# A change to a kernel

A Trainium2 kernel in raw Bass. Each change is traced through the code before it is run; then its result is given, and at the end why.

## The inputs

From the reference program:

~~~python
kernel_name = 'mk_perceiver_d1_seqx_r4_9e3074'
~~~

The reference program's inputs, by name, type and shape:

~~~text
x: float32 [4, 256, 256]
ctx_512: float32 [4, 4096, 128]
L0_xattn_Wq: float32 [256, 256]
L0_xattn_Wkv: float32 [512, 128]
L0_xattn_Wo: float32 [256, 256]
L0_attn_in_proj_w: float32 [1024, 256]
L0_attn_conv_w: float32 [512, 1, 4]
L0_attn_conv_b: float32 [512]
L0_attn_x_proj_w: float32 [48, 512]
L0_attn_dt_proj_w: float32 [512, 16]
L0_attn_dt_proj_b: float32 [512]
L0_attn_A_log: float32 [512, 16]
L0_attn_D: float32 [512]
L0_attn_out_proj_w: float32 [256, 512]
L0_ffn_w_gate: float32 [1024, 256]
L0_ffn_w_up: float32 [1024, 256]
L0_ffn_w_down: float32 [256, 1024]
~~~

## The kernel

This version passes the check below. Parts that the changes do not touch are left out, as marked.

~~~python
from contextlib import ExitStack
import concourse.bass as bass
from concourse import mybir
F32 = mybir.dt.float32
BF16 = mybir.dt.bfloat16
ALU = mybir.AluOpType
ACT = mybir.ActivationFunctionType
AX_X = mybir.AxisListType.X
P = 128
B = 4
NQ = 256
NK = 4096
D = 256
DL = 128
NH = 16
DH = D // NH
QT = NQ // P
DT = D // P
KT = NK // P
NC = NK // 512
HG = P // DH
HT = NH // HG
STEPS = KT // 4
UNITS = QT * NC
LEAD = 6
PARTS_K = (0, 0, 0, 1, 1, 2)
PARTS_Q = (0, 1, 2, 0, 1, 0)
SROWS = len(PARTS_K) * DH
MROWS = SROWS + 2
VW = DH + 1
K_ON_POOL = (0, 1, 2, 3, 12, 13, 14, 15)
RING = 4
EPS = 1e-5
SPACING = 3.6
E = 2 * D
ET = E // P
NS = 16
NX = 3 * NS
FI = 1024
FT = FI // P
ROUND = 1.5 * 2.0 ** 23
NLN = 3
VSTEPS = 132
NWEIGHTS = 11
LOADS = 2 * len(PARTS_K) * 16
def _timetable():
    banks, jobs = {}, {}
    def bank(h, s, *use):
        banks.setdefault((h, s), []).append(use)
    def job(h, s, *what):
        jobs.setdefault((h, s), []).append(what)
# ... lines 52 to 63 left out
    for i, at in enumerate([(1, 2), (1, 4), (1, 6), (1, 7)]):
        bank(*at, "in", i)
    at = iter([(1, 3), (1, 5), (1, 4), (1, 6), (1, 7), (2, 0), (2, 1), (2, 2)])
# ... lines 67 to 79 left out
    for n in range(NS):
        T = 34 + int(SPACING * n)
# ... lines 82 to 103 left out
    for t, at in enumerate((((13, 4), (13, 4), (13, 6), (13, 7), (13, 5), (14, 0), (14, 1), (14, 2), (14, 3), (14, 5), (14, 7)),
                            ((14, 0), (14, 4), (14, 2), (14, 7), (14, 6), (15, 0), (15, 1), (15, 2), (15, 3), (15, 5), (15, 7)))):
# ... lines 106 to 119 left out
BANKS, JOBS = _timetable()
MIXER = ("in", "xproj", "dt", "mixout", "xqT", "gate", "up", "hT", "down")
MIXER_JOBS = ("take_residual", "tap", "silu", "softplus_nabs", "softplus_exp", "softplus_u", "softplus_ln",
              "softplus_sum", "start_y", "decay", "state", "gate_y", "x_scale", "quantise_x", "h_max",
              "h_scale", "quantise_h")
SETUP, AFTER = "setup", "after"
def beside(h, s):
    return BANKS.get((h, s), []) + JOBS.get((h, s), [])
def _order(table, keep=lambda what: True):
    return [what for h in range(NH) for s in range(STEPS) for what in table.get((h, s), ()) if keep(what)]
K_FIRST = [(0, c) for c in range(NC)] + [(1, c) for c in range(3)]
def k_unit(h):
    return (1, h + 3, 0) if h < 5 else (0, h - 5, 1) if h < 13 else (1, h - 13, 1)
def v_unit(h):
    return (1, h, 0) if h < NC else (0, h - NC, 1)
USES_FIRST = [("sums",), ("xnT", "att"), ("q", 0), ("q", 1)]
for _i in range(len(K_FIRST)):
    USES_FIRST += [("K", _i)] + ([("V", _i)] if _i < NC else [])
USES_FIRST += [("max", NH - 1)]
USES = _order(BANKS)
USES_LAST = [("proj", 0, 0), ("proj", 0, 1), ("xnT", "mix")] + _order(BANKS, lambda u: u[0] in MIXER)
LAST = [("proj", 0, 0), ("proj", 0, 1)]
for _h in range(NH):
    for _s in range(STEPS):
        LAST += [_w for _w in beside(_h, _s) if _w[0] in MIXER + MIXER_JOBS or "mix" in _w or "ffn" in _w]
NF, NU = len(USES_FIRST), len(USES)
assert NF % 2 == 0 and NU % 2 == 0
IN_FIRST = {u: i + 1 for i, u in enumerate(USES_FIRST)}
IN_ROUND = {u: i + 1 for i, u in enumerate(USES)}
IN_LAST = {u: i + 1 for i, u in enumerate(USES_LAST)}
def is_(b, part):
    return isinstance(b, str) and b == part
def bank_uses(b):
    return IN_ROUND if not isinstance(b, str) else IN_FIRST if b == SETUP else IN_LAST
def nth_use(b, use):
    if isinstance(b, str):
        i = IN_FIRST[use] if b == SETUP else IN_LAST[use]
        return (i - 1) % 2, (0 if b == SETUP else (NF + B * NU) // 2) + (i + 1) // 2
    i = IN_ROUND[use]
    return (i - 1) % 2, b * (NU // 2) + (NF // 2 + (i + 1) // 2)
def nth(b, per, n, first=0):
    if isinstance(b, str):
        return n if b == SETUP else B * per + first + n
    return b * per + (first + n)
def build(nc, x, ctxT, wqT, wkT, wvT, woR, winT, conv_w, conv_b, xprojT, dtwT, dtb, A_log, Dw, woutT,
          wgT, wuT, wdT, ident, out):
    es = ExitStack()
    with es:
        def sb(name, shape, dt=F32):
            return es.enter_context(nc.sbuf_tensor(name, shape, dt))
        def sem(name):
            return es.enter_context(nc.semaphore(name))
        def flat(t):
            return t[:, :, :].rearrange("p a b -> p (a b)")
        wq_s = sb("wq_s", [P, DT, D])
        wk_s = sb("wk_s", [DL, D])
# ... lines 176 to 183 left out
        id_f = sb("id_f", [P, P])
        id_b = sb("id_b", [P, P], BF16)
        wg_q = sb("wg_q", [P, DT, FI], BF16)
        wu_q = sb("wu_q", [P, DT, FI], BF16)
        wd_q = sb("wd_q", [P, FT, D], BF16)
        wsum = sb("wsum", [P, 3])
        wmean = sb("wmean", [P, 3])
        winv = sb("winv", [P, 3])
        gscale = sb("gscale", [P, 1])
# ... lines 193 to 197 left out
        xnT = sb("xnT", [P, DT, NQ])
# ... lines 199 to 205 left out
        kpart = sb("kpart", [P, 3, HT, NK], BF16)
        krest = sb("krest", [P, 512])
        ctx_c = sb("ctx_c", [DL, 2, 512])
        v_all = sb("v_all", [P, NH, KT, VW])
        kp = sb("kp", [P, RING, NK], BF16)
# ... lines 211 to 214 left out
        ones_f = oT[:, 0, 0:P]
        mx = sb("mx", [P, 2, QT, NC])
        negm = sb("negm", [P, QT])
# ... lines 218 to 227 left out
        u_s = sb("u_s", [P, ET, NQ])
# ... lines 229 to 244 left out
        u_b = flat(u_s).bitcast(BF16)
        f_qT = u_b[:, 0:DT * NQ].rearrange("p (a b) -> p a b", a=DT)
        f_q = u_b[:, DT * NQ:DT * NQ + QT * D].rearrange("p (a b) -> p a b", a=QT)
        d_b = flat(delta).bitcast(BF16)
        f_hq = d_b[:, 0:FI]
        f_hT = d_b[:, FI:2 * FI].rearrange("p (a b) -> p a b", a=FT)
        f_relu = flat(hs)
        f_sq = flat(dA)
        f_h = flat(dBu)
        raw = [kpart[:, i, 0, :].bitcast(F32) for i in range(3)]
        ps_s = es.enter_context(nc.psum_tensor("ps_s", [P, 2, 512], F32))
        ps_m = es.enter_context(nc.psum_tensor("ps_m", [P, 3, 512], F32))
        ps_o = es.enter_context(nc.psum_tensor("ps_o", [P, 512], F32))
        misc = [es.enter_context(nc.psum_tensor(f"misc{k}", [P, 512], F32)) for k in range(2)]
        misc_b = [m[:, :].bitcast(BF16) for m in misc]
        bcd = nc.dram_tensor("bc_scratch", [2 * NS, NQ], F32, kind="Internal").ap()
        s_w = sem("weights_loaded")
        s_raw = sem("ffn_weights_loaded")
        s_cst = sem("ones_set")
        s_tot = sem("weight_sums_ready")
        s_alog = sem("exp_a_log_ready")
        s_x = sem("x_loaded")
        s_taken = sem("residual_taken")
        s_win = sem("in_proj_loaded")
        s_dtw = sem("dt_proj_loaded")
        s_ctx = {"K": sem("ctx_for_k_loaded"), "V": sem("ctx_for_v_loaded")}
        s_slot = [sem(f"head_slot{i}_loaded") for i in range(RING)]
        s_wo = [sem("wo_even_loaded"), sem("wo_odd_loaded")]
        s_xfull = [sem("misc_bank0_filled"), sem("misc_bank1_filled")]
        s_xfree = [sem("misc_bank0_read"), sem("misc_bank1_read")]
        s_v = sem("vector_step")
        s_var = {k: sem(f"variance_{k}") for k in ("att", "mix", "ffn")}
        s_ln = {k: sem(f"log_variance_{k}") for k in ("att", "mix", "ffn")}
        s_rstd = {k: sem(f"rstd_{k}") for k in ("att", "mix", "ffn")}
        s_xn = {k: sem(f"normalised_{k}") for k in ("att", "mix", "ffn")}
        s_kr = sem("k_less_hi_on_pool_ready")
        s_kmid = sem("k_mid_ready")
        s_klo = sem("k_lo_ready")
# ... lines 283 to 314 left out
        def fill_wait(eng, b, use):
            k, n = nth_use(b, use)
            if not isinstance(n, int) or n > 1:
                eng.wait_ge(s_xfree[k], n - 1)
        def full_wait(eng, b, use):
            k, n = nth_use(b, use)
            eng.wait_ge(s_xfull[k], n)
        def free_wait(eng, b, use):
            k, n = nth_use(b, use)
            eng.wait_ge(s_xfree[k], n)
        def slot_loads(b, h):
            return nth(b, NH // RING * LOADS, (h // RING + 1) * LOADS)
        block = es.enter_context(nc.Block())
        @block.sync
        def _(sp):
            def load_head(h, which=range(len(PARTS_K))):
                slot, t, r = h % RING, (h % NH) // HG, (h % HG) * DH
                for i in which:
                    rows = slice(i * DH, (i + 1) * DH)
                    sp.dma_start(kp[rows, slot, :], kpart[r:r + DH, PARTS_K[i], t, :]).then_inc(s_slot[slot], 16)
                    sp.dma_start(qp[rows, slot, :], qpart[r:r + DH, PARTS_Q[i], t, :]).then_inc(s_slot[slot], 16)
            def load_ctx(batch, kind, c):
                src = ctxT[0:1] if isinstance(batch, int) else ctxT[bass.ds(batch, 1)]
                sp.dma_start(ctx_c[:, "KV".index(kind), :],
                             src[:, :, c * 512:(c + 1) * 512].rearrange("a p n -> (a p) n")).then_inc(s_ctx[kind], 16)
            def load_wo(h):
                sp.dma_start(wo_s[:, (h + 1) % 2, :], woR[h % NH]).then_inc(s_wo[(h + 1) % 2], 16)
            def load_bc(n, which="BC"):
                for k, s_k in enumerate((s_B, s_C)):
                    if "BC"[k] in which:
                        row = bcd[k * NS + n:k * NS + n + 1, :]
                        sp.dma_start(bc[:, n % 2, k, :], row.broadcast_to([P, NQ])).then_inc(s_k[n % 2], 16)
            def rows_of(t):
                return t.rearrange("a (t p) d -> p (a t) d", p=P)
            def mixer_side(b, what, dst):
# ... lines 350 to 352 left out
                if what == ("dt", 0):
                    free_wait(sp, b, ("xproj",))
                    sp.dma_start(bcd, dbc[NS:NX, :]).then_inc(s_bcw, 16)
                if what == ("dt", 1):
# ... lines 357 to 366 left out
                if what == ("down", QT - 1):
                    free_wait(sp, b, ("down", QT - 1))
                    sp.dma_start(rows_of(dst), x2[:, :, :]).then_inc(s_out, 16)
            sp.sem_inc(s_out, 16)
            sp.dma_start(x_next[:, :, :], rows_of(x[0:1])).then_inc(s_x, 16)
            for dst, src in ((id_f, ident), (wq_s, wqT), (wk_s, wkT), (wv_s, wvT), (cw_s, conv_w),
                             (cb_s, conv_b), (xp_s, xprojT), (dtb_s, dtb), (a_s, A_log),
                             (d_s, Dw), (wout_s, woutT)):
                sp.dma_start(dst[:, :] if len(dst.shape) == 2 else dst[:, :, :], src).then_inc(s_w, 16)
            for i, src in enumerate((wgT, wuT, wdT)):
                sp.dma_start(raw[i], src).then_inc(s_raw, 16)
            load_wo(NH - 1)
            load_ctx(0, "K", 0)
            load_ctx(0, "V", 0)
            for i in range(len(K_FIRST)):
                full_wait(sp, SETUP, ("K", i))
                load_ctx(0, "K", K_FIRST[i + 1][1] if i + 1 < len(K_FIRST) else k_unit(0)[1])
                if i < NC:
                    full_wait(sp, SETUP, ("V", i))
                    load_ctx(0, "V", (i + 1) % NC)
            sp.wait_ge(s_klo, NC)
            sp.wait_ge(s_q, QT)
            for h in range(RING - 1):
                load_head(h)
            with sp.Fori(0, B) as b:
                following = sp.snap((b + 1) % B)
                before = sp.snap((b + (B - 1)) % B)
                for h in range(NH):
                    free_wait(sp, b, ("proj", max(h - 1, 0), 1))
                    load_wo(h)
                    for s in range(STEPS):
                        if s == 0:
                            sp.wait_ge(s_s, nth(b, 2 * NH * STEPS, 2 * h * STEPS + 1))
                            sp.sem_inc(s_gap, 1)
                            if h + RING - 1 == HG:
                                sp.wait_ge(s_klo, nth(b, NH, 5, len(K_FIRST)))
                                sp.sem_inc(s_gap, 1)
                            if h + RING - 1 == NH:
                                sp.wait_ge(s_klo, nth(b, NH, 13, len(K_FIRST)))
                                sp.sem_inc(s_gap, 1)
                                sp.wait_ge(s_q, nth(b, QT, QT, QT))
# ... lines 408 to 410 left out
                        for what in beside(h, s):
                            if what[0] in ("K", "V"):
                                unit = k_unit if what[0] == "K" else v_unit
                                _, c, later = unit((h + 1) % NH)
                                full_wait(sp, b, what)
                                load_ctx(following if later or h + 1 == NH else b, what[0], c)
                            if what == ("norm_stats", "mix"):
# ... lines 418 to 424 left out
        def _(pe):
            mm = nc.tensor.matmul
            def transpose_rows(src, ident_t, dst):
                for d in range(DT):
                    for t in range(QT):
                        last = nc.tensor.transpose(dst[:, d * NQ + t * P:d * NQ + (t + 1) * P],
                                                   src[:, t, d * P:(d + 1) * P], ident_t[:, :])
                return last
            def pass1(b, U):
                h, u = U // UNITS, U % UNITS
                slot = h % RING
                if u == 0:
                    pe.wait_ge(s_slot[slot], slot_loads(b, h))
                if not is_(b, SETUP) and U < UNITS + LEAD + 3:
                    pe.wait_ge(s_red, nth(b, NH * UNITS, UNITS + LEAD))
                elif not is_(b, SETUP) or U >= 3:
                    pe.wait_ge(s_red, nth(b, NH * UNITS, U - 2))
                t, c = u // NC, u % NC
                mm(ps_m[:, U % 3, :], qp[0:SROWS, slot, t * P:(t + 1) * P], kp[0:SROWS, slot, c * 512:(c + 1) * 512],
                   start=True, stop=True).then_inc(s_m, 1)
            def pass2(b, h, s, half):
                slot, i = h % RING, 2 * (h * STEPS + s) + half
                if s == 0 and half == 0:
                    if h:
                        free_wait(pe, b, ("max", h - 1))
                    else:
                        pe.wait_ge(s_xfree[1], b * (NU // 2) + NF // 2)
                if i != 1:
                    pe.wait_ge(s_exp, nth(b, 2 * NH * STEPS, max(i - 1, 0), 1))
                for j in range(2):
                    k = 4 * s + 2 * half + j
# ... lines 456 to 458 left out
            def pv(b, T):
                h, s = (T - 1) // STEPS % NH, (T - 1) % STEPS
                pe.wait_ge(s_exp, nth(b, 2 * NH * STEPS, 2 * T, 1))
                if s == 0:
                    pe.wait_ge(s_oT, nth(b, NH, h + 1))
                for j in range(4):
                    last = mm(ps_o[32 * j:32 * j + VW, 0:NQ], v_all[:, h, 4 * s + j, :],
                              prob[:, s % 2, j * NQ:(j + 1) * NQ], start=(s == 0), stop=(s == STEPS - 1))
                last.then_inc(s_pv, 1)
            def fill(b, use):
                kind, k = use[0], nth_use(b, use)[0]
                ps_x, px_b = misc[k], misc_b[k]
                if kind == "sums":
                    mm(ps_x[:, 0:3], ones_f[:, :], wsum[:, 0:3], start=True, stop=True).then_inc(s_xfull[k], 1)
                    return
                if kind == "K":
                    t = K_FIRST[use[1]][0] if is_(b, SETUP) else k_unit(use[1])[0]
                    pe.wait_ge(s_ctx["K"], nth(b, 16 * NH, 16 * (use[1] + 1), 16 * len(K_FIRST)))
                    fill_wait(pe, b, use)
                    last = mm(ps_x[:, :], wk_s[:, t * P:(t + 1) * P], ctx_c[:, 0, :], start=True, stop=True)
                if kind == "V":
                    t = 0 if is_(b, SETUP) else v_unit(use[1])[0]
                    pe.wait_ge(s_ctx["V"], nth(b, 16 * NH, 16 * (use[1] + 1), 16 * NC))
                    fill_wait(pe, b, use)
                    for j in range(4):
                        last = mm(ps_x[:, j * P:(j + 1) * P], ctx_c[:, 1, j * P:(j + 1) * P],
                                  wv_s[:, t * P:(t + 1) * P], start=True, stop=True)
                if kind == "max":
                    pe.wait_ge(s_mrow, 1 if is_(b, SETUP) else nth(b, NH, use[1] + 2))
                    fill_wait(pe, b, use)
                    for t in range(QT):
                        last = nc.tensor.transpose(px_b[0:MROWS, t * P:(t + 1) * P], mrow[:, t, :], id_b[:, :])
                if kind == "proj":
                    h, t = use[1], use[2]
                    if t == 0:
                        pe.wait_ge(s_oT, nth(b, NH, h + 1))
                        pe.wait_ge(s_wo[h % 2], nth(b, NH // 2 * 16, (h // 2 + 1) * 16))
                    fill_wait(pe, b, use)
                    last = mm(ps_x[:, 0:D + 1], oT[:, h % 2, t * P:(t + 1) * P], wo_s[:, h % 2, :], start=True, stop=True)
                if kind == "xnT":
                    pe.wait_ge(s_xn[use[1]], nth(b, 1, 1, use[1] == "att"))
                    fill_wait(pe, b, use)
                    last = transpose_rows(xn, id_f, ps_x)
                if kind == "q":
                    free_wait(pe, b, ("xnT", "att"))
                    fill_wait(pe, b, use)
                    for d in range(DT):
                        last = mm(ps_x[:, 0:NQ], wq_s[:, d, use[1] * P:(use[1] + 1) * P], xnT[:, d, :],
                                  start=(d == 0), stop=(d == DT - 1))
                if kind == "in":
                    if use[1] == 0:
                        pe.wait_ge(s_win, nth(b, 16, 16))
                        free_wait(pe, b, ("xnT", "mix"))
                    fill_wait(pe, b, use)
                    for j in range(2):
                        e = 2 * use[1] + j
# ... lines 515 to 530 left out
                if kind == "mixout":
                    t = use[1]
                    if t == 0:
                        pe.wait_ge(s_yz, nth(b, 1, 1))
                    fill_wait(pe, b, use)
                    for e in range(ET):
                        last = mm(ps_x[:, 0:D], y_s[:, e, t * P:(t + 1) * P], wout_s[:, e, :],
                                  start=(e == 0), stop=(e == ET - 1))
                if kind == "xqT":
                    pe.wait_ge(s_q8, nth(b, 1, 1))
                    fill_wait(pe, b, use)
                    last = transpose_rows(f_q, id_b, px_b)
                if kind in ("gate", "up"):
                    w, t, c = (wg_q if kind == "gate" else wu_q), use[1], use[2]
                    if kind == "gate" and t == 0 and c == 0:
                        free_wait(pe, b, ("xqT",))
                    fill_wait(pe, b, use)
                    for d in range(DT):
                        last = mm(ps_x[:, :], f_qT[:, d, t * P:(t + 1) * P], w[:, d, c * 512:(c + 1) * 512],
                                  start=(d == 0), stop=(d == DT - 1))
                if kind == "hT":
                    pe.wait_ge(s_hq, nth(b, 2 * QT, 2 * use[1] + 2))
                    fill_wait(pe, b, use)
                    for i in range(FT):
                        last = nc.tensor.transpose(px_b[:, i * P:(i + 1) * P], f_hq[:, i * P:(i + 1) * P], id_b[:, :])
                if kind == "down":
                    free_wait(pe, b, ("hT", use[1]))
                    fill_wait(pe, b, use)
                    for i in range(FT):
                        last = mm(ps_x[:, 0:D], f_hT[:, i, :], wd_q[:, i, :], start=(i == 0), stop=(i == FT - 1))
                last.then_inc(s_xfull[k], 1)
            pe.wait_ge(s_w, 16 * NWEIGHTS)
            pe.wait_ge(s_cst, 1)
            pe.wait_ge(s_tot, 1)
            for use in USES_FIRST[:-1]:
                fill(SETUP, use)
            pe.wait_ge(s_exp, 1)
            for j in range(4):
                mm(ps_o[32 * j:32 * j + VW, 0:NQ], v_all[:, NH - 1, j, :], prob[:, 1, j * NQ:(j + 1) * NQ],
                   start=True, stop=False)
            for U in range(UNITS):
                pass1(SETUP, U)
            fill(SETUP, ("max", NH - 1))
            for U in range(UNITS, UNITS + LEAD):
                pass1(SETUP, U)
            with pe.Fori(0, B) as b:
                for h in range(NH):
                    for s in range(STEPS):
                        T = h * STEPS + s
                        pass1(b, UNITS + LEAD + 2 * T)
                        pass2(b, h, s, 0)
                        for use in BANKS.get((h, s), []):
                            fill(b, use)
                        pass1(b, UNITS + LEAD + 2 * T + 1)
                        pass2(b, h, s, 1)
# ... lines 586 to 590 left out
        def _(act):
            f = nc.scalar.activation
            def exp_step(b, s, T):
                for half in range(2):
                    i = 2 * T + half
                    act.wait_ge(s_s, nth(b, 2 * NH * STEPS, i + 1))
                    f(prob[:, s % 2, half * 512:(half + 1) * 512], ps_s[:, i % 2, :], ACT.Exp).then_inc(s_exp, 1)
            def copy_sums(b, h):
                act.wait_ge(s_pv, nth(b, NH * STEPS, h * STEPS + 1))
                f(oT[:, h % 2, :], ps_o[:, 0:NQ], ACT.Copy).then_inc(s_oT, 1)
            def work(b, what):
                kind = what[0]
                if what in bank_uses(b):
                    k = nth_use(b, what)[0]
                    ps_x, px_b, x_free = misc[k], misc_b[k], s_xfree[k]
                if kind == "K":
                    t, c = K_FIRST[what[1]] if is_(b, SETUP) else k_unit(what[1])[:2]
                    full_wait(act, b, what)
                    if not is_(b, SETUP) or what[1]:
                        act.wait_ge(s_klo, nth(b, NH, what[1], len(K_FIRST)))
                    if not is_(b, SETUP) and what[1] in (5, 13):
                        act.wait_ge(s_slot[3], slot_loads(b, what[1] + 2))
                    f(krest[:, :], ps_x[:, :], ACT.Copy)
                    f(kpart[:, 0, t, c * 512:(c + 1) * 512], ps_x[:, :], ACT.Copy).then_inc(x_free, 1)
                if kind == "V":
                    t, c = (0, what[1]) if is_(b, SETUP) else v_unit(what[1])[:2]
                    full_wait(act, b, what)
                    f(v_all[:, t * HG:(t + 1) * HG, 4 * c:4 * c + 4, 0:DH].rearrange("p h j d -> p j h d"),
                      ps_x[:, :].rearrange("p (j h d) -> p j h d", j=4, h=HG), ACT.Copy).then_inc(x_free, 1)
                if kind == "max":
                    full_wait(act, b, what)
                    f(qp[SROWS:MROWS, (what[1] + 1) % RING, :], px_b[SROWS:MROWS, 0:NQ], ACT.Copy).then_inc(x_free, 1)
                if kind == "norm_ln":
                    k = what[1]
                    act.wait_ge(s_var[k], nth(b, 1, 1, k == "att"))
                    f(lnv[:, :], ve[:, :], ACT.Ln).then_inc(s_ln[k], 1)
                    act.wait_ge(s_ln[k], nth(b, 1, 1, k == "att"))
                    f(rstd[:, :], lnv[:, :], ACT.Exp, scale=-0.5).then_inc(s_rstd[k], 1)
                if kind == "xnT":
                    full_wait(act, b, what)
                    f(flat(xnT), ps_x[:, :], ACT.Copy).then_inc(x_free, 1)
                if kind == "q":
                    if what[1] == 0 and not is_(b, SETUP):
                        act.wait_ge(s_scan, nth(b, 2 * NS, 2 * NS))
                    full_wait(act, b, what)
                    f(qrest[:, what[1], :], ps_x[:, 0:NQ], ACT.Copy, scale=DH ** -0.5).then_inc(x_free, 1)
                if kind == "in":
                    i = what[1]
                    full_wait(act, b, what)
                    dst = xpad[:, 2 * i:2 * i + 2, 3:] if i < 2 else zs[:, 2 * i - 4:2 * i - 2, :]
                    f(dst, ps_x[:, :].rearrange("p (a b) -> p a b", a=2), ACT.Copy).then_inc(x_free, 1)
                if kind == "tap":
                    tap, half = what[1:]
# ... lines 644 to 715 left out
        def _(pool):
            g = nc.gpsimd
            def input_of(b, n):
                pool.wait_ge(s_B[n % 2], nth(b, NS // 2 * 16, (n // 2 + 1) * 16))
                if n:
                    pool.wait_ge(s_scan, nth(b, 2 * NS, 2 * n))
                g.tensor_tensor(dBu[:, :, :], u_s[:, :, :], bc[:, n % 2, 0:1, :].broadcast_to([P, ET, NQ]),
                                ALU.mult).then_inc(s_dBu, 1)
            def work(b, what):
                kind = what[0]
                if kind == "K_sub" and not is_(b, SETUP) and what[1] in K_ON_POOL:
                    t, c = k_unit(what[1])[:2]
                    free_wait(pool, b, ("K", what[1]))
                    g.tensor_tensor(krest[:, :], krest[:, :], kpart[:, 0, t, c * 512:(c + 1) * 512],
                                    ALU.subtract).then_inc(s_kr, 1)
                if kind == "K_mid":
                    t, c = K_FIRST[what[1]] if is_(b, SETUP) else k_unit(what[1])[:2]
                    cols = slice(c * 512, (c + 1) * 512)
                    pool.wait_ge(s_kmid, nth(b, NH, what[1] + 1, len(K_FIRST)))
                    g.tensor_tensor(kpart[:, 2, t, cols], krest[:, :], kpart[:, 1, t, cols], ALU.subtract).then_inc(s_klo, 1)
                if kind == "tap" and what[1] and what[2]:
                    tap = what[1]
                    pool.wait_ge(s_tap, nth(b, 8, 2 * tap + 2))
                    if tap > 1:
                        pool.wait_ge(s_conv, nth(b, 3, tap - 1))
                    src = (None, delta, u_s, delta)[tap]
                    g.tensor_tensor(flat(xc), flat(xc), flat(src), ALU.add).then_inc(s_conv, 1)
                if kind == "softplus_sum":
                    pool.wait_ge(s_sr, nth(b, 1, 1))
                    g.tensor_tensor(flat(delta), flat(delta), flat(hs), ALU.subtract).then_inc(s_du, 1)
                    pool.wait_ge(s_du, nth(b, 2, 1))
                    g.tensor_tensor(flat(u_s), flat(delta), flat(xc), ALU.mult).then_inc(s_du, 1)
                if kind == "start_y":
                    pool.wait_ge(s_du, nth(b, 2, 2))
                    input_of(b, 0)
                if kind == "state" and what[2]:
                    n = what[1]
                    h_n = states[n % 2]
                    if n + 1 < NS:
                        input_of(b, n + 1)
                    if is_(b, AFTER):
                        return
                    pool.wait_ge(s_C[n % 2], nth(b, NS // 2 * 16, (n // 2 + 1) * 16))
                    pool.wait_ge(s_scan, nth(b, 2 * NS, 2 * n + 2))
                    g.tensor_tensor(h_n[:, :, :], h_n[:, :, :], bc[:, n % 2, 1:2, :].broadcast_to([P, ET, NQ]),
                                    ALU.mult).then_inc(s_hc, 1)
                    pool.wait_ge(s_hc, nth(b, NS, n + 1))
                    if n:
                        pool.wait_ge(s_y, nth(b, NS, n))
                    else:
                        pool.wait_ge(s_y0, nth(b, 1, 1))
                    g.tensor_tensor(flat(y_s), flat(y_s), flat(h_n), ALU.add).then_inc(s_y, 1)
                if kind == "gate_y":
                    pool.wait_ge(s_y, nth(b, NS, NS))
                    pool.wait_ge(s_silu, nth(b, 2, 2))
                    g.tensor_tensor(flat(y_s), flat(y_s), flat(zs), ALU.mult).then_inc(s_yz, 1)
            g.memset(ones_f[:, :], 1.0).then_inc(s_cst, 1)
            for i in range(len(K_FIRST)):
                work(SETUP, ("K_mid", i))
            with pool.Fori(0, B) as b:
                for h in range(NH):
                    for s in range(STEPS):
                        for what in beside(h, s):
                            work(b, what)
            for what in LAST:
                work(AFTER, what)
        @block.vector
        def _(dve):
            v = nc.vector
            chain = [0]
            base = [0]
            def link(ins):
                chain[0] += 1
                ins.then_inc(s_v, 1)
                dve.wait_ge(s_v, base[0] + chain[0])
            def reduce_unit(b, U):
                h, u = U // UNITS, U % UNITS
                dve.wait_ge(s_m, nth(b, NH * UNITS, U + 1))
                v.tensor_reduce(mx[:, h % 2, u // NC, u % NC:u % NC + 1], ps_m[:, U % 3, :], AX_X, ALU.max).then_inc(s_red, 1)
                if u == UNITS - 1:
                    head_max(b, h)
            def head_max(b, h):
                dve.wait_ge(s_red, nth(b, NH * UNITS, (h + 1) * UNITS))
                link(v.tensor_reduce(negm[:, :], mx[:, h % 2, :, :], AX_X, ALU.max, negate=True))
                if h >= 2:
                    full_wait(dve, b, ("max", h - 2))
                elif h == 1:
                    dve.wait_ge(s_xfull[1], b * (NU // 2) + NF // 2)
                link(v.tensor_copy(mrow[:, :, SROWS], negm[:, :]))
                v.tensor_tensor(mrow[:, :, SROWS + 1], negm[:, :], mrow[:, :, SROWS], ALU.subtract).then_inc(s_mrow, 1)
            def quantise(src, dst, scale):
                link(v.tensor_scalar(src, src, scale, ROUND, ALU.mult, ALU.add))
                link(v.tensor_scalar(src, src, ROUND - 128.0, ROUND + 127.0, ALU.max, ALU.min))
                return v.tensor_scalar(dst, src, -ROUND, None, ALU.add)
            def norm_stats(b, k):
                src = {"att": x_next, "mix": xm, "ffn": x2}[k]
                if k == "att":
                    dve.wait_ge(s_x, nth(b, 16, 16, 16))
                if k == "ffn":
                    free_wait(dve, b, ("mixout", QT - 1))
                for t in range(QT):
                    last = v.bn_stats(stats[:, t, :], src[:, t, :])
                link(last)
                v.memset(nt[:, :], 0.0)
                for t in range(QT):
                    last = v.bn_aggr(mv[:, t, :], stats[:, t, :])
                link(last)
                v.tensor_scalar(ve[:, :], mv[:, :, 1], EPS, None, ALU.add).then_inc(s_var[k], 1)
            def norm_rows(b, k):
                src = {"att": x_next, "mix": xm, "ffn": x2}[k]
                dve.wait_ge(s_rstd[k], nth(b, 1, 1, k == "att"))
                link(v.tensor_tensor(nt[:, :], rstd[:, :], rstd[:, :], ALU.mult))
                link(v.tensor_tensor(nt[:, :], nt[:, :], ve[:, :], ALU.mult))
                link(v.tensor_scalar(nt[:, :], nt[:, :], -0.5, 1.5, ALU.mult, ALU.add))
                link(v.tensor_tensor(rstd[:, :], rstd[:, :], nt[:, :], ALU.mult))
                if k == "att" and not is_(b, SETUP):
                    full_wait(dve, b, ("xnT", "mix"))
                if k == "ffn" and not is_(b, AFTER):
                    full_wait(dve, b, ("xnT", "att"))
                if k == "ffn" and is_(b, AFTER):
                    full_wait(dve, b, ("xnT", "mix"))
                for t in range(QT):
                    last = v.tensor_scalar(xn[:, t, :], src[:, t, :], mv[:, t, 0:1], rstd[:, t:t + 1],
                                           ALU.subtract, ALU.mult)
                return last
            def work(b, what):
# ... lines 842 to 850 left out
                if kind == "take_residual":
                    free_wait(dve, b, ("proj", 0, QT - 1))
                    dve.wait_ge(s_out, nth(b, 16, 0, 16))
                    link(v.tensor_copy(flat(xm), flat(xa)))
                    v.tensor_copy(flat(xa), flat(x_next)).then_inc(s_taken, 1)
                    dve.wait_ge(s_taken, nth(b, 1, 1))
                if kind == "norm_stats":
                    norm_stats(b, what[1])
                if what == ("norm_rows", "mix"):
                    v.memset(xpad[:, :, 0:3], 0.0)
                    norm_rows(b, "mix").then_inc(s_xn["mix"], 1)
                if what == ("norm_rows", "att"):
                    norm_rows(b, "att").then_inc(s_xn["att"], 1)
                if what == ("norm_rows", "ffn"):
                    norm_rows(b, "ffn").then_inc(s_xn["ffn"], 1)
                if kind == "x_scale":
                    dve.wait_ge(s_xn["ffn"], nth(b, 1, 1))
                    link(v.tensor_reduce(f_am[:, :], xn[:, :, :], AX_X, ALU.max, apply_absolute_value=True))
                    link(v.tensor_scalar(f_am[:, :], f_am[:, :], EPS, None, ALU.max))
# ... lines 870 to 873 left out
                    last = quantise(xn[:, t, :], f_q[:, t, :], f_s[:, t:t + 1])
                    if t == QT - 1:
                        last.then_inc(s_q8, 1)
                        link(v.tensor_tensor(f_c[:, :], f_am[:, :], f_am[:, :], ALU.mult))
                        link(v.tensor_tensor(f_c[:, :], f_c[:, :], f_am[:, :], ALU.mult))
                        link(v.tensor_scalar(f_c[:, :], f_c[:, :], gscale[:, 0:1], None, ALU.mult))
                if kind == "K_sub" and (is_(b, SETUP) or what[1] not in K_ON_POOL):
                    t, c = K_FIRST[what[1]] if is_(b, SETUP) else k_unit(what[1])[:2]
                    free_wait(dve, b, ("K", what[1]))
                    link(v.tensor_tensor(krest[:, :], krest[:, :], kpart[:, 0, t, c * 512:(c + 1) * 512],
                                         ALU.subtract))
                if kind == "K_mid":
                    t, c = K_FIRST[what[1]] if is_(b, SETUP) else k_unit(what[1])[:2]
                    if not is_(b, SETUP) and what[1] in K_ON_POOL:
                        dve.wait_ge(s_kr, nth(b, len(K_ON_POOL), K_ON_POOL.index(what[1]) + 1))
                    v.tensor_copy(kpart[:, 1, t, c * 512:(c + 1) * 512], krest[:, :]).then_inc(s_kmid, 1)
                if kind == "q_parts":
                    t = what[1]
                    if not is_(b, SETUP):
                        dve.wait_ge(s_slot[(NH - 1) % RING], slot_loads(b, NH - 1))
                    free_wait(dve, b, ("q", t))
                    link(v.tensor_copy(qpart[:, 0, t, :], qrest[:, t, :]))
                    link(v.tensor_tensor(qrest[:, t, :], qrest[:, t, :], qpart[:, 0, t, :], ALU.subtract))
                    link(v.tensor_copy(qpart[:, 1, t, :], qrest[:, t, :]))
                    v.tensor_tensor(qpart[:, 2, t, :], qrest[:, t, :], qpart[:, 1, t, :], ALU.subtract).then_inc(s_q, 1)
                if kind == "softplus_nabs":
                    free_wait(dve, b, ("dt", 1))
                    v.scalar_tensor_tensor(u_s[:, :, :], delta[:, :, :], -1.0, delta[:, :, :], ALU.mult, ALU.min).then_inc(s_nabs, 1)
                if kind == "softplus_u":
                    dve.wait_ge(s_se, nth(b, 1, 1))
                    v.tensor_scalar(hs[:, :, :], u_s[:, :, :], 1.0, None, ALU.add).then_inc(s_su, 1)
                if kind == "softplus_sum":
                    dve.wait_ge(s_sl, nth(b, 1, 1))
# ... lines 907 to 933 left out
                if kind == "mixout":
                    t = what[1]
                    full_wait(dve, b, what)
                    v.tensor_tensor(x2[:, t, :], xm[:, t, :], ps_x[:, 0:D], ALU.add).then_inc(x_free, 1)
                if kind == "up":
                    t, c = what[1:]
                    cols = slice(c * 512, (c + 1) * 512)
                    dve.wait_ge(s_sq, nth(b, 2 * QT, 2 * t + c + 1))
                    if t:
                        dve.wait_ge(s_hq, nth(b, 2 * QT, 2 * t + c - 1))
                    full_wait(dve, b, what)
                    v.tensor_tensor(f_h[:, cols], f_sq[:, cols], ps_x[:, :], ALU.mult).then_inc(x_free, 1)
                if kind == "h_max":
                    t, c = what[1:]
                    free_wait(dve, b, ("up", t, c))
                    link(v.tensor_reduce(f_hm2[:, t, c:c + 1], f_h[:, c * 512:(c + 1) * 512], AX_X, ALU.max,
                                         apply_absolute_value=True))
# ... lines 951 to 957 left out
                if kind == "quantise_h":
                    t, c = what[1:]
                    cols = slice(c * 512, (c + 1) * 512)
                    if t and c == 0:
                        full_wait(dve, b, ("hT", t - 1))
                    quantise(f_h[:, cols], f_hq[:, cols], f_m[:, t:t + 1]).then_inc(s_hq, 1)
                if kind == "down":
                    t = what[1]
                    full_wait(dve, b, what)
                    v.scalar_tensor_tensor(x2[:, t, :], ps_x[:, 0:D], f_os[:, t:t + 1], x2[:, t, :], ALU.mult, ALU.add).then_inc(x_free, 1)
            v.memset(kp[96:128, :, :], 1.0)
            v.memset(v_all[:, :, :, DH:VW], 1.0)
            v.memset(ps_o[:, :], 0.0)
            v.memset(mrow[:, :, :], 0.0)
            v.memset(xa[:, :, :], 0.0)
            v.memset(v_all[:, NH - 1, :, 0:DH], 0.0)
            v.memset(prob[:, 1, :], 1.0).then_inc(s_exp, 1)
            norm_stats(SETUP, "att")
            norm_rows(SETUP, "att").then_inc(s_xn["att"], 1)
            dve.wait_ge(s_w, 16 * NWEIGHTS)
            link(v.tensor_copy(id_b[:, :], id_f[:, :]))
            dve.wait_ge(s_alog, 1)
            link(v.tensor_scalar(a_s[:, :, :], a_s[:, :, :], -1.0, None, ALU.mult))
            dve.wait_ge(s_raw, 16 * 3)
            for i in range(3):
                last = v.tensor_reduce(wsum[:, i:i + 1], raw[i], AX_X, ALU.add, apply_absolute_value=True)
            last.then_inc(s_tot, 1)
            full_wait(dve, SETUP, ("sums",))
            link(v.tensor_scalar(wmean[:, :], misc[0][:, 0:3], 1.0 / (FI * D), EPS, ALU.mult, ALU.max))
            link(v.reciprocal(winv[:, :], wmean[:, :]))
            link(v.tensor_tensor(gscale[:, :], wmean[:, 0:1], wmean[:, 0:1], ALU.mult))
            link(v.tensor_scalar(gscale[:, :], gscale[:, :], wmean[:, 1:2], 127.0 ** -3, ALU.mult, ALU.mult))
            for i, w in enumerate((wg_q, wu_q, wd_q)):
                link(v.tensor_scalar(raw[i], raw[i], winv[:, i:i + 1], ROUND, ALU.mult, ALU.add))
                link(v.tensor_scalar(raw[i], raw[i], ROUND - 1.0, ROUND + 1.0, ALU.max, ALU.min))
                link(v.tensor_scalar(flat(w), raw[i], -ROUND, None, ALU.add))
            v.memset(negm[:, :], 0.0).then_inc(s_xfree[0], 1)
            for t in range(QT):
                work(SETUP, ("q_parts", t))
            for i in range(len(K_FIRST)):
                work(SETUP, ("K_sub", i))
                work(SETUP, ("K_mid", i))
            for U in range(UNITS + LEAD):
                reduce_unit(SETUP, U)
            before = chain[0]
            chain[0] = 0
            with dve.Fori(0, B) as b:
                base[0] = b * VSTEPS + before
                for h in range(NH):
                    for s in range(STEPS):
                        T = h * STEPS + s
                        reduce_unit(b, UNITS + LEAD + 2 * T)
# ... lines 1010 to 1019 left out
def kernel(**inputs):
# ... lines 1021 to 1024 left out
    def rows(w, n):
        return np.ascontiguousarray(w.reshape(n, P, -1).transpose(1, 0, 2))
# ... lines 1027 to 1053 left out
    aps = {k: nc.dram_tensor(f"in_{k}", w.shape, mybir.dt.from_np(w.dtype), kind="ExternalInput").ap()
           for k, w in arrays.items()}
    out = nc.dram_tensor("out_0", (B, NQ, D), F32, kind="ExternalOutput").ap()
# ... lines 1057 to 1060 left out
~~~

## The check

Each version is built for the chip and then run in the instruction-level simulator with its race detector on. The run must end, and the outputs must be finite and agree with the reference within bounds. A version can fail by a data race, a semaphore race, a deadlock, NaN or inf, wrong values, a read of memory that it has not written, or a refusal by the build. The simulator fills memory that was never written with NaN and refuses most reads of bytes that still belong to an earlier tile. The race detector takes semaphore waits and drains, with what follows from them, as order. Queue order serves between TensorE's matmuls and transposes, except in the row-tile case below; on another engine it does not order a compute instruction's write after an earlier compute instruction's read, whatever the distance. It also counts as data races, when nothing orders them, two engines on one PSUM bank and 32-partition quadrant, reads included; two matmuls from different row tiles of one tiling mode into one bank and quadrant; and two Pool instructions in which different Q7 cores both read or both write the same 16 partitions, the cores being counted from each operand's start partition. A wait on an engine's compute instruction covers its earlier compute instructions. Most reads of SBUF or PSUM bytes last written under another tensor's name are refused, padding included.

## Change 1, to the kernel above

~~~diff
--- before.py
+++ after.py
@@ -132,9 +132,9 @@
     return (1, h + 3, 0) if h < 5 else (0, h - 5, 1) if h < 13 else (1, h - 13, 1)
 def v_unit(h):
     return (1, h, 0) if h < NC else (0, h - NC, 1)
-USES_FIRST = [("sums",), ("xnT", "att"), ("q", 0), ("q", 1)]
+USES_FIRST = [("xnT", "att"), ("q", 0), ("q", 1)]
 for _i in range(len(K_FIRST)):
-    USES_FIRST += [("K", _i)] + ([("V", _i)] if _i < NC else [])
+    USES_FIRST += [("K", _i)] + ([("V", _i)] if _i < NC else []) + ([("sums",)] if _i == 3 else [])
 USES_FIRST += [("max", NH - 1)]
 USES = _order(BANKS)
 USES_LAST = [("proj", 0, 0), ("proj", 0, 1), ("xnT", "mix")] + _order(BANKS, lambda u: u[0] in MIXER)
@@ -251,7 +251,8 @@
         f_relu = flat(hs)
         f_sq = flat(dA)
         f_h = flat(dBu)
-        raw = [kpart[:, i, 0, :].bitcast(F32) for i in range(3)]
+        raw = [kp[:, i, :].bitcast(F32) for i in range(3)]
+        rest_of = (krest, flat(u_s)[:, 0:512])
         ps_s = es.enter_context(nc.psum_tensor("ps_s", [P, 2, 512], F32))
         ps_m = es.enter_context(nc.psum_tensor("ps_m", [P, 3, 512], F32))
         ps_o = es.enter_context(nc.psum_tensor("ps_o", [P, 512], F32))
@@ -262,6 +263,7 @@
         s_raw = sem("ffn_weights_loaded")
         s_cst = sem("ones_set")
         s_tot = sem("weight_sums_ready")
+        s_tern = sem("ternary_weights_ready")
         s_alog = sem("exp_a_log_ready")
         s_x = sem("x_loaded")
         s_taken = sem("residual_taken")
@@ -373,19 +375,20 @@
                              (cb_s, conv_b), (xp_s, xprojT), (dtb_s, dtb), (a_s, A_log),
                              (d_s, Dw), (wout_s, woutT)):
                 sp.dma_start(dst[:, :] if len(dst.shape) == 2 else dst[:, :, :], src).then_inc(s_w, 16)
+            load_ctx(0, "K", 0)
+            load_ctx(0, "V", 1)
             for i, src in enumerate((wgT, wuT, wdT)):
                 sp.dma_start(raw[i], src).then_inc(s_raw, 16)
             load_wo(NH - 1)
-            load_ctx(0, "K", 0)
-            load_ctx(0, "V", 0)
             for i in range(len(K_FIRST)):
-                full_wait(sp, SETUP, ("K", i))
-                load_ctx(0, "K", K_FIRST[i + 1][1] if i + 1 < len(K_FIRST) else k_unit(0)[1])
-                if i < NC:
-                    full_wait(sp, SETUP, ("V", i))
-                    load_ctx(0, "V", (i + 1) % NC)
+                full_wait(sp, SETUP, ("V" if i < NC else "K", i))
+                if i + 2 < len(K_FIRST):
+                    load_ctx(0, "KV"[i % 2], K_FIRST[i + 2][1])
+            load_ctx(0, "V", v_unit(0)[1])
+            load_ctx(0, "K", k_unit(0)[1])
             sp.wait_ge(s_klo, NC)
             sp.wait_ge(s_q, QT)
+            sp.wait_ge(s_tern, 1)
             for h in range(RING - 1):
                 load_head(h)
             with sp.Fori(0, B) as b:
@@ -469,19 +472,26 @@
                 kind, k = use[0], nth_use(b, use)[0]
                 ps_x, px_b = misc[k], misc_b[k]
                 if kind == "sums":
-                    mm(ps_x[:, 0:3], ones_f[:, :], wsum[:, 0:3], start=True, stop=True).then_inc(s_xfull[k], 1)
-                    return
+                    pe.wait_ge(s_tot, 1)
+                    fill_wait(pe, b, use)
+                    last = mm(ps_x[:, 0:3], ones_f[:, :], wsum[:, 0:3], start=True, stop=True)
                 if kind == "K":
                     t = K_FIRST[use[1]][0] if is_(b, SETUP) else k_unit(use[1])[0]
-                    pe.wait_ge(s_ctx["K"], nth(b, 16 * NH, 16 * (use[1] + 1), 16 * len(K_FIRST)))
-                    fill_wait(pe, b, use)
-                    last = mm(ps_x[:, :], wk_s[:, t * P:(t + 1) * P], ctx_c[:, 0, :], start=True, stop=True)
+                    buf = use[1] % 2 if is_(b, SETUP) else 0
+                    if is_(b, SETUP):
+                        pe.wait_ge(s_ctx["KV"[buf]], 16 * (use[1] // 2 + 1))
+                    else:
+                        pe.wait_ge(s_ctx["K"], nth(b, 16 * NH, 16 * (use[1] + 1), 16 * ((len(K_FIRST) + 1) // 2)))
+                    fill_wait(pe, b, use)
+                    last = mm(ps_x[:, :], wk_s[:, t * P:(t + 1) * P], ctx_c[:, buf, :], start=True, stop=True)
                 if kind == "V":
                     t = 0 if is_(b, SETUP) else v_unit(use[1])[0]
-                    pe.wait_ge(s_ctx["V"], nth(b, 16 * NH, 16 * (use[1] + 1), 16 * NC))
+                    buf = use[1] % 2 if is_(b, SETUP) else 1
+                    if not is_(b, SETUP):
+                        pe.wait_ge(s_ctx["V"], nth(b, 16 * NH, 16 * (use[1] + 1), 16 * (len(K_FIRST) // 2)))
                     fill_wait(pe, b, use)
                     for j in range(4):
-                        last = mm(ps_x[:, j * P:(j + 1) * P], ctx_c[:, 1, j * P:(j + 1) * P],
+                        last = mm(ps_x[:, j * P:(j + 1) * P], ctx_c[:, buf, j * P:(j + 1) * P],
                                   wv_s[:, t * P:(t + 1) * P], start=True, stop=True)
                 if kind == "max":
                     pe.wait_ge(s_mrow, 1 if is_(b, SETUP) else nth(b, NH, use[1] + 2))
@@ -561,7 +571,6 @@
                 last.then_inc(s_xfull[k], 1)
             pe.wait_ge(s_w, 16 * NWEIGHTS)
             pe.wait_ge(s_cst, 1)
-            pe.wait_ge(s_tot, 1)
             for use in USES_FIRST[:-1]:
                 fill(SETUP, use)
             pe.wait_ge(s_exp, 1)
@@ -573,6 +582,7 @@
             fill(SETUP, ("max", NH - 1))
             for U in range(UNITS, UNITS + LEAD):
                 pass1(SETUP, U)
+            pe.wait_ge(s_cst, 2)
             with pe.Fori(0, B) as b:
                 for h in range(NH):
                     for s in range(STEPS):
@@ -606,11 +616,13 @@
                 if kind == "K":
                     t, c = K_FIRST[what[1]] if is_(b, SETUP) else k_unit(what[1])[:2]
                     full_wait(act, b, what)
-                    if not is_(b, SETUP) or what[1]:
+                    if not is_(b, SETUP):
                         act.wait_ge(s_klo, nth(b, NH, what[1], len(K_FIRST)))
+                    elif what[1] >= 2:
+                        act.wait_ge(s_klo, what[1] - 1)
                     if not is_(b, SETUP) and what[1] in (5, 13):
                         act.wait_ge(s_slot[3], slot_loads(b, what[1] + 2))
-                    f(krest[:, :], ps_x[:, :], ACT.Copy)
+                    f(rest_of[what[1] % 2 if is_(b, SETUP) else 0][:, :], ps_x[:, :], ACT.Copy)
                     f(kpart[:, 0, t, c * 512:(c + 1) * 512], ps_x[:, :], ACT.Copy).then_inc(x_free, 1)
                 if kind == "V":
                     t, c = (0, what[1]) if is_(b, SETUP) else v_unit(what[1])[:2]
@@ -732,7 +744,8 @@
                     t, c = K_FIRST[what[1]] if is_(b, SETUP) else k_unit(what[1])[:2]
                     cols = slice(c * 512, (c + 1) * 512)
                     pool.wait_ge(s_kmid, nth(b, NH, what[1] + 1, len(K_FIRST)))
-                    g.tensor_tensor(kpart[:, 2, t, cols], krest[:, :], kpart[:, 1, t, cols], ALU.subtract).then_inc(s_klo, 1)
+                    rest = rest_of[what[1] % 2 if is_(b, SETUP) else 0]
+                    g.tensor_tensor(kpart[:, 2, t, cols], rest[:, :], kpart[:, 1, t, cols], ALU.subtract).then_inc(s_klo, 1)
                 if kind == "tap" and what[1] and what[2]:
                     tap = what[1]
                     pool.wait_ge(s_tap, nth(b, 8, 2 * tap + 2))
@@ -772,6 +785,8 @@
             g.memset(ones_f[:, :], 1.0).then_inc(s_cst, 1)
             for i in range(len(K_FIRST)):
                 work(SETUP, ("K_mid", i))
+            pool.wait_ge(s_tern, 1)
+            g.memset(kp[96:128, :, :], 1.0).then_inc(s_cst, 1)
             with pool.Fori(0, B) as b:
                 for h in range(NH):
                     for s in range(STEPS):
@@ -880,13 +895,15 @@
                 if kind == "K_sub" and (is_(b, SETUP) or what[1] not in K_ON_POOL):
                     t, c = K_FIRST[what[1]] if is_(b, SETUP) else k_unit(what[1])[:2]
                     free_wait(dve, b, ("K", what[1]))
-                    link(v.tensor_tensor(krest[:, :], krest[:, :], kpart[:, 0, t, c * 512:(c + 1) * 512],
+                    rest = rest_of[what[1] % 2 if is_(b, SETUP) else 0]
+                    link(v.tensor_tensor(rest[:, :], rest[:, :], kpart[:, 0, t, c * 512:(c + 1) * 512],
                                          ALU.subtract))
                 if kind == "K_mid":
                     t, c = K_FIRST[what[1]] if is_(b, SETUP) else k_unit(what[1])[:2]
                     if not is_(b, SETUP) and what[1] in K_ON_POOL:
                         dve.wait_ge(s_kr, nth(b, len(K_ON_POOL), K_ON_POOL.index(what[1]) + 1))
-                    v.tensor_copy(kpart[:, 1, t, c * 512:(c + 1) * 512], krest[:, :]).then_inc(s_kmid, 1)
+                    rest = rest_of[what[1] % 2 if is_(b, SETUP) else 0]
+                    v.tensor_copy(kpart[:, 1, t, c * 512:(c + 1) * 512], rest[:, :]).then_inc(s_kmid, 1)
                 if kind == "q_parts":
                     t = what[1]
                     if not is_(b, SETUP):
@@ -965,38 +982,45 @@
                     t = what[1]
                     full_wait(dve, b, what)
                     v.scalar_tensor_tensor(x2[:, t, :], ps_x[:, 0:D], f_os[:, t:t + 1], x2[:, t, :], ALU.mult, ALU.add).then_inc(x_free, 1)
-            v.memset(kp[96:128, :, :], 1.0)
+            norm_stats(SETUP, "att")
+            norm_rows(SETUP, "att").then_inc(s_xn["att"], 1)
             v.memset(v_all[:, :, :, DH:VW], 1.0)
             v.memset(ps_o[:, :], 0.0)
             v.memset(mrow[:, :, :], 0.0)
             v.memset(xa[:, :, :], 0.0)
             v.memset(v_all[:, NH - 1, :, 0:DH], 0.0)
             v.memset(prob[:, 1, :], 1.0).then_inc(s_exp, 1)
-            norm_stats(SETUP, "att")
-            norm_rows(SETUP, "att").then_inc(s_xn["att"], 1)
             dve.wait_ge(s_w, 16 * NWEIGHTS)
-            link(v.tensor_copy(id_b[:, :], id_f[:, :]))
+            v.tensor_copy(id_b[:, :], id_f[:, :])
             dve.wait_ge(s_alog, 1)
             link(v.tensor_scalar(a_s[:, :, :], a_s[:, :, :], -1.0, None, ALU.mult))
-            dve.wait_ge(s_raw, 16 * 3)
-            for i in range(3):
-                last = v.tensor_reduce(wsum[:, i:i + 1], raw[i], AX_X, ALU.add, apply_absolute_value=True)
-            last.then_inc(s_tot, 1)
-            full_wait(dve, SETUP, ("sums",))
-            link(v.tensor_scalar(wmean[:, :], misc[0][:, 0:3], 1.0 / (FI * D), EPS, ALU.mult, ALU.max))
-            link(v.reciprocal(winv[:, :], wmean[:, :]))
-            link(v.tensor_tensor(gscale[:, :], wmean[:, 0:1], wmean[:, 0:1], ALU.mult))
-            link(v.tensor_scalar(gscale[:, :], gscale[:, :], wmean[:, 1:2], 127.0 ** -3, ALU.mult, ALU.mult))
-            for i, w in enumerate((wg_q, wu_q, wd_q)):
-                link(v.tensor_scalar(raw[i], raw[i], winv[:, i:i + 1], ROUND, ALU.mult, ALU.add))
-                link(v.tensor_scalar(raw[i], raw[i], ROUND - 1.0, ROUND + 1.0, ALU.max, ALU.min))
-                link(v.tensor_scalar(flat(w), raw[i], -ROUND, None, ALU.add))
-            v.memset(negm[:, :], 0.0).then_inc(s_xfree[0], 1)
             for t in range(QT):
                 work(SETUP, ("q_parts", t))
             for i in range(len(K_FIRST)):
                 work(SETUP, ("K_sub", i))
                 work(SETUP, ("K_mid", i))
+                if i < 3:
+                    if i == 0:
+                        dve.wait_ge(s_raw, 16 * 3)
+                    last = v.tensor_reduce(wsum[:, i:i + 1], raw[i], AX_X, ALU.add, apply_absolute_value=True)
+                    if i == 2:
+                        last.then_inc(s_tot, 1)
+                if i == 4:
+                    full_wait(dve, SETUP, ("sums",))
+                    sums = nth_use(SETUP, ("sums",))[0]
+                    v.tensor_scalar(wmean[:, :], misc[sums][:, 0:3], 1.0 / (FI * D), EPS, ALU.mult,
+                                    ALU.max).then_inc(s_xfree[sums], 1)
+                    free_wait(dve, SETUP, ("sums",))
+                    link(v.reciprocal(winv[:, :], wmean[:, :]))
+                    link(v.tensor_tensor(gscale[:, :], wmean[:, 0:1], wmean[:, 0:1], ALU.mult))
+                    link(v.tensor_scalar(gscale[:, :], gscale[:, :], wmean[:, 1:2], 127.0 ** -3, ALU.mult, ALU.mult))
+                if 5 <= i < 8:
+                    k, w = i - 5, (wg_q, wu_q, wd_q)[i - 5]
+                    link(v.tensor_scalar(raw[k], raw[k], winv[:, k:k + 1], ROUND, ALU.mult, ALU.add))
+                    link(v.tensor_scalar(raw[k], raw[k], ROUND - 1.0, ROUND + 1.0, ALU.max, ALU.min))
+                    last = v.tensor_scalar(flat(w), raw[k], -ROUND, None, ALU.add)
+                    if i == 7:
+                        last.then_inc(s_tern, 1)
             for U in range(UNITS + LEAD):
                 reduce_unit(SETUP, U)
             before = chain[0]
~~~

### Trace

1. The hunks, in order.
- `USES_FIRST`: `sums` moves behind `("V", 3)`; setup bank parities shift.
- `raw` moves from `kpart` to `kp` slots 0..2; `rest_of = (krest, flat(u_s)[:, 0:512])`.
- New semaphore `s_tern`.
- SP: setup context chunks alternate between the two `ctx_c` halves; wait on `s_tern` before `load_head`.
- PE: `sums` gains `s_tot` and `fill_wait`; K and V fills pick `buf`; new `s_ctx` offsets; `s_cst >= 2` before the loop.
- ACT: K wait on `s_klo` loosened by one; the copy goes to `rest_of`.
- Pool: `rest_of`; memset of `kp[96:128]` after `s_tern`.
- DVE: `rest_of`; norm first; `id_b` link dropped; weight quantisation spread over the K loop.

2. Bank numbering. New positions: xnT 1, q0 2, q1 3, K0 4, V0 5, K1 6, V1 7, K2 8, V2 9, K3 10, V3 11, sums 12, K4 13, V4 14, K5 15, V5 16, K6 17, V6 18, K7 19, V7 20, K8 21, K9 22, K10 23, max 24. NF stays 24 and max stays on bank 1 at count 12, matching `s_xfree[1] >= NF // 2`. `sums` is bank 1, n = 6; its `fill_wait` needs `s_xfree[1] >= 5`, the K3 copy. DVE reads `misc[1]` and raises the count to 6; V4 (bank 1, n = 7) waits for 6. One reader per fill, one increment per use: counts hold. ACT's setup driver is left out.

3. Context loads. Chunk i goes to half i % 2 with column `K_FIRST[i][1]`; for i < 8 that is i, which V i needs too. SP waits for the last fill that reads the half (V i, or K i for i ≥ 8) before loading i + 2, for i ≤ 8. K half loads: chunks 0, 2, 4, 6, 8, 10, six loads, 96 = `16 * ((11 + 1) // 2)`. V half: 1, 3, 5, 7, 9, five loads, 80 = `16 * (11 // 2)`. PE waits `16 * (i // 2 + 1)`: 16 at i = 0 and 1, 48 at i = 4, 96 at i = 10. Each next load on a semaphore follows a fill that waited for the previous one, so one load is in flight per semaphore. The two trailing loads follow `full_wait` on K9 and K10. V fills rely on the K i wait earlier on PE. Closed.

4. Can `sums` deadlock? `s_tot` needs DVE trip 2: K_sub 2 needs K2 freed (position 8) and `s_raw >= 48`; both come before position 12. DVE trip 4 runs K_sub 4 first, which needs K4 (position 13, bank 0, n = 7, waits for V3 freed), and ACT's `s_klo >= 3`, given by Pool after K_mid 2. Then DVE frees `sums`, and V4 proceeds. `s_tern` comes at trip 7 and needs K7 only. No cycle forms.

5. `rest_of` rotation. ACT at K i ≥ 2 waits `s_klo >= i - 1`, Pool's read for unit i − 2, the same buffer; that Pool instruction waited on `s_kmid`, DVE's read. K0 and K1 write fresh buffers. The first loop K waits `s_klo >= 11`, covering K10's `krest` and K9's `u_s` slice. Later `u_s` writers include ACT taps (left out), DVE after `free_wait ("dt", 1)`, which follows ACT, and Pool. Those printed are ordered through ACT's wait. ACT writes the slice under the name `u_s` before any read.

6. `raw` in `kp`. `kp[:, i, :]` is 4096 bf16 = 2048 fp32, the same as before. The SP DMA writes it, DVE reads after `s_raw >= 48`. The reduce at trips 0..2 against the in-place write at trips 5..7: `link` waits in K_sub 3 cover earlier DVE instructions. The unlinked last read of `raw[0]`, `raw[1]` is covered by `s_tern`, raised by a later DVE instruction. `load_head` follows `sp.wait_ge(s_tern, 1)`. `winv` is linked; `wmean` is covered by `free_wait`.

7. Link count. Dropped: `id_b`, `wmean`, three final quantise links. All are in setup, and `before = chain[0]` is computed, so `VSTEPS` is untouched. `id_b` is followed by the linked `a_s` op, and PE reads it after `s_mrow`. The removed `negm` memset only carried the free; `head_max` writes `negm` before reading.

8. The moved memset. `SROWS` = 96, `MROWS` = 98. `load_head` writes rows 0..95; the memset writes 96..127: disjoint. Setup `pass1` reads `kp[0:SROWS]` only. The reads of rows 96 and 97 lie in left-out `pass2` lines inside the loop, behind `pe.wait_ge(s_cst, 2)`. The memset overwrites `raw` rows 96..127 after `pool.wait_ge(s_tern, 1)`. `s_cst >= 1`: both increments come from Pool, and the second follows `s_tern`, which depends on PE fills after that wait.

9. Neighbours of the new Pool instruction. The check counts Q7 cores from each operand's start partition. The memset starts at partition 96, so cores 0 and 1 write partitions 96..127. Its predecessor, `K_mid` 10, writes `kpart[:, 2, ...]` from partition 0, so cores 6 and 7 write partitions 96..127. Different cores both write the same 16 partitions; the rule as stated names partitions and asks for no shared bytes. The Trainium skill, "GPSIMD Engine Reference", says consecutive Pool instructions are no barrier between cores, and asks for a wait on the earlier one's semaphore where the later one reads partitions that a different core wrote.

10. Does a wait order them? Between them stands only `pool.wait_ge(s_tern, 1)`. `s_tern` follows DVE trip 7, whose K_sub 7 follows ACT's K7 copy, which waited `s_klo >= 6`. That covers Pool's `K_mid` 0..5. `K_mid` 6..10 are not covered: no printed line has Pool wait on `s_klo`. `K_mid` 10's own wait `s_kmid >= 11` reaches ACT's K10 and `s_klo >= 9`, covering units 0..8; units 9 and 10 stay unordered with the memset. The successor is exposed too: the first loop Pool work waits through ACT on `s_klo >= 11`, not on `s_cst >= 2`, though PE's wait precedes the loop's K fill and so orders that side. Every other printed Pool operand starts at partition 0, where the core mapping agrees, so this conflict is new.

11. Weighing. Counts, banks, context halves and the `rest_of` rotation close. The Pool memset at partition 96 has no order after `K_mid` 9 and 10, on every schedule. The remaining doubt is whether the detector applies its core rule across different tensors. Forecast: a data race is reported at the memset, late in setup.

Verdict before the run: it fails with a data race (chance of passing: 27 in 100).

### Result

The version failed with a data race.

~~~text
RaceCondition: Serialization hazard (Pool instruction with Q7 core 6 writing SBUF partitions 96-111 then Pool instruction with Q7 core 0 writing SBUF partitions 96-111): the earlier instruction is Pool instruction #17 and engine Pool is only synchronized with Pool instructions through #15 when the current instruction issues; two Q7 cores both reading, or both writing, the same 16 SBUF partitions at the same time can corrupt data and hang the Pool engine (seen on trn2 hardware). Make the Pool engine wait for the earlier instruction's completion before it issues the current one.
Earlier instruction:
I-6177 :  PL TensorTensor wait:S[k_mid_ready]>=11 out=[dt.bfloat16@kpart_set+21504:[[24576, 128], [1, 512]]] in=[dt.float32@krest_set:[[512, 128], [1, 512]], dt.bfloat16@kpart_set+13312:[[24576, 128], [1, 512]]] op=AluOpType.subtract  update:S[k_lo_ready]++1
Current instruction:
I-6179 :  PL Memset wait:S[ternary_weights_ready]>=1 out=[dt.bfloat16@kp_set+1572864:[[16384, 32], [1, 16384]]] mode=Const constant=16256  update:S[ones_set]++1
~~~

## Trying a fix

Steps 9 and 10: #17 is `K_mid` 10, reached by core 6, and #15 is `K_mid` 8. The memset of `kp[96:128]` reaches partitions 96-111 by core 0. A Pool wait for `s_klo` at `len(K_FIRST)` = 11 must precede it.

~~~diff
--- before.py
+++ after.py
@@ -787,4 +787,5 @@
                 work(SETUP, ("K_mid", i))
             pool.wait_ge(s_tern, 1)
+            pool.wait_ge(s_klo, len(K_FIRST))
             g.memset(kp[96:128, :, :], 1.0).then_inc(s_cst, 1)
             with pool.Fori(0, B) as b:
~~~

All 11 setup increments of `s_klo` come from Pool instructions queued before the wait, so it is reachable and covers `K_mid` 9 and 10. Later increments come from Pool after the wait, so none races. The first loop Pool work follows a PE fill behind `s_cst >= 2`, which orders the memset before it. What remains is a second race behind this one, likely only in left-out lines. Chance of passing: 86 in 100.

The patched version passed the check.

The run confirms that completing all 11 setup `K_mid` instructions before the memset cures the race, in the simulator and not on a chip. It gives up only the overlap of that memset with `K_mid` 9 and 10. The forecast's "The first loop Pool work follows a PE fill" leans on the left-out timetable; the pass agrees but does not test it alone. Issuing the memset from VectorE after a wait on `s_tern`, with its increment of `s_cst`, would be another place to mend; that was not run.

## Why change 1 failed

The deciding rule comes from the message and the check: two unordered Pool instructions may not have different Q7 cores both read or both write the same 16 partitions, with the cores counted from each operand's start partition. Shared bytes are not required. Before the change the memset of `kp[96:128]` ran on VectorE, where no Q7 rule applied. The message reports corruption and hangs on trn2.

The trace in hindsight. Steps 9 and 10 decided it, and what they say of the memset and the `K_mid` instructions before it holds. Step 11's doubt is settled: the detector applies the rule across different tensors, `kpart` and `kp`. Step 10's second suspicion, the memset's successor, brought no report in the patched version, which adds no Pool wait after the memset; this fits the order through PE's `pe.wait_ge(s_cst, 2)` that the step itself names. Steps 2, 5 and 8 leaned on left-out ACT and `pass2` lines; the patched version keeps those hunks and passes, which clears them in the simulator.

To carry over. When an instruction is moved onto Pool, count the Q7 cores from the start partition of each operand. Check that Pool has waited, directly or through a chain, for the completion of every earlier Pool instruction in which a different core writes partitions that the new one writes, or reads partitions that it reads, even in another tensor, or that an explicit Pool drain stands between. Check the Pool instructions that follow likewise.
